# A change to a kernel

A Trainium2 kernel in raw Bass. Each change is traced through the code before it is run; then its result is given, and at the end why.

## The inputs

From the reference program:

~~~python
kernel_name = 'mk_seq_postln_d1_jaxref_r4_b56138'
_drawn_inputs = setup_inputs
def setup_inputs(seed: int=0):
    np.random.seed(seed)
    _w = jnp.asarray
    def _L0_attn_setup():
        import jax, jax.numpy as jnp
        import numpy as np
        import math
        D_MODEL = 512
        NUM_HEADS = 16
        HEAD_DIM = D_MODEL // NUM_HEADS
        key = jax.random.key(seed)
        k_x, k_wqkv, k_bqkv, k_wo, k_bo = jax.random.split(key, 5)
        B, S = (2, 512)
        scale = 1.0 / math.sqrt(D_MODEL)
        return {'x': jax.random.normal(k_x, (B, S, D_MODEL), dtype=jnp.float32), 'w_qkv': jax.random.normal(k_wqkv, (3 * D_MODEL, D_MODEL), dtype=jnp.float32) * scale, 'b_qkv': jax.random.normal(k_bqkv, (3 * D_MODEL,), dtype=jnp.float32) * 0.01, 'w_out': jax.random.normal(k_wo, (D_MODEL, D_MODEL), dtype=jnp.float32) * scale, 'b_out': jax.random.normal(k_bo, (D_MODEL,), dtype=jnp.float32) * 0.01}
    _L0_attn_in = _L0_attn_setup()
    def _L0_ffn_setup():
        import jax, jax.numpy as jnp
        import numpy as np
        ZERO_POINT = 128.0
        def _dequant(wq, scale):
            return (wq.astype(jnp.float32) - ZERO_POINT) * scale[:, None]
        key = jax.random.key(seed)
        ks = jax.random.split(key, 7)
        H, I = (512, 2048)
        B, S = (2, 512)
        hidden_state = jax.random.normal(ks[0], (B, S, H), dtype=jnp.float32)
        gate_w = jax.random.randint(ks[1], (I, H), 0, 64, dtype=jnp.int32)
        up_w = jax.random.randint(ks[2], (I, H), 0, 64, dtype=jnp.int32)
        down_w = jax.random.randint(ks[3], (H, I), 0, 64, dtype=jnp.int32)
        gate_scale = jax.random.uniform(ks[4], (I,), dtype=jnp.float32) * 0.02
        up_scale = jax.random.uniform(ks[5], (I,), dtype=jnp.float32) * 0.02
        down_scale = jax.random.uniform(ks[6], (H,), dtype=jnp.float32) * 0.02
        return {'hidden_state': hidden_state, 'gate_w': gate_w, 'gate_scale': gate_scale, 'up_w': up_w, 'up_scale': up_scale, 'down_w': down_w, 'down_scale': down_scale}
    _L0_ffn_in = _L0_ffn_setup()
    _d = {'L0_attn_x': _L0_attn_in['x'], 'L0_attn_w_qkv': _L0_attn_in['w_qkv'], 'L0_attn_b_qkv': _L0_attn_in['b_qkv'], 'L0_attn_w_out': _L0_attn_in['w_out'], 'L0_attn_b_out': _L0_attn_in['b_out'], 'L0_ffn_gate_w': _L0_ffn_in['gate_w'], 'L0_ffn_gate_scale': _L0_ffn_in['gate_scale'], 'L0_ffn_up_w': _L0_ffn_in['up_w'], 'L0_ffn_up_scale': _L0_ffn_in['up_scale'], 'L0_ffn_down_w': _L0_ffn_in['down_w'], 'L0_ffn_down_scale': _L0_ffn_in['down_scale']}
    _x0 = _d['L0_attn_x']
    _d['L0_attn_x'] = jax.random.normal(jax.random.fold_in(jax.random.key(seed), 1), (4, 512, 512), dtype=_x0.dtype)
    del _x0
    return _d
def setup_inputs(seed=0):
    import zlib
    import numpy as np
    out = dict(_drawn_inputs(seed))
    spreads = {}
    factors = {}
    for name, (base, spread) in spreads.items():
        noise = np.random.default_rng([zlib.crc32(name.encode()), seed]).standard_normal(out[name].shape)
        drawn = base * np.exp(spread * noise) if base else spread * noise
        out[name] = jnp.asarray(drawn.astype(out[name].dtype))
    for name, factor in factors.items():
        out[name] = (out[name] * factor).astype(out[name].dtype)
    return out
~~~

## The kernel

This version passes the check below. Parts that the changes do not touch are left out, as marked.

~~~python
import concourse.bass as bass
from concourse import mybir
from contextlib import ExitStack
from itertools import chain
def postln_block_kernel(nc: bass.Bass, x, w_qkv, b_qkv, w_out, b_out, gate_w, gate_scale, up_w, up_scale,
                        down_w, down_scale, out):
    F32, F32R, I32 = mybir.dt.float32, mybir.dt.float32r, mybir.dt.int32
    ALU, ACT = mybir.AluOpType, mybir.ActivationFunctionType
    P = 128
    B, S, D = x.shape
    HD = 32
    H = D // HD
    I = gate_w.shape[0]
    ND = D // P
    NT = S // P
    NI = I // P
    HG = P // HD
    NG = H // HG
    NE = 3 * D
# ... lines 20 to 22 left out
    STEPS = NT * HG
    X_STEPS = [8, 10, 12, 14]
    AHEAD = 2
# ... lines 26 to 31 stand in the diff
    STACK = 3 * HD
    STACK_DMAS = 6 * 16
    FRONT = ([("x", c) for c in range(ND)] + [("q", 0), ("k", 0)] + [("v", t) for t in range(NT)] +
             [("q", 1), ("k", 1)])
    def filling(first, ahead, g):
        jobs = [("q", g + 2), ("k", g + 2)] if ahead or g + 2 < NG else []
        if g == 0 and not first:
# ... lines 39 to 55 left out
        jobs = []
# ... lines 57 to 64 left out
    class Jobs:
# ... lines 66 to 68 left out
        def bank(self, *job):
            return self.place[job] % 2
        def done(self, *job):
            return self.batches * (PER_BATCH // 2) + self.place[job] // 2 + 1
# ... lines 73 to 75 left out
    def jobs_of(b, first, ahead):
        if first:
            return Jobs(0, batch_jobs(True, ahead), len(FRONT))
        return Jobs(b - 1, batch_jobs(False, ahead), len(FRONT) + IN_FIRST)
    def jobs_before(b):
        return Jobs(b - 1, batch_jobs(False, True), len(FRONT) + IN_FIRST - PER_BATCH)
    y1_dram = nc.dram_tensor("y1_scratch", (B * S, D), F32, kind="Internal").ap()
# ... lines 83 to 88 stand in the diff
    FIRST_PIECES = [("g", 0), ("u", 0)] + [("d", 0, t) for t in range(ND)]
    def pieces_at(i):
        r, t = i // TPR + 1, i % TPR
        return ([("g", i + 1), ("u", i + 1)] if i + 1 < NI else []) + [("d", r, t) if r < NI // TPR else ("y", t)]
    PIECES = FIRST_PIECES + [p for i in range(NI) for p in pieces_at(i)]
    WEIGHTS = [p for p in PIECES if p[0] != "y"]
    INTS = 10
    HIDS = NT
# ... lines 97 to 102 stand in the diff
    with ctx:
        def sb(name, shape, dt=F32, where=ctx):
            return where.enter_context(nc.sbuf_tensor(name, shape, dt))
        def sem(name):
            return ctx.enter_context(nc.semaphore(name))
        def sem_pair(name):
            return [sem(f"{name}{i}") for i in range(2)]
        ident = sb("ident", [P, P])
        x_tok = sb("x_tok", [P, NT, D])
# ... lines 112 to 117 stand in the diff
        ln_rstd = sb("ln_rstd", [P, NT])
        half_power = sb("half_power", [P, NT])
        att = ExitStack()
        q_stack = [sb(f"q_stack{i}", [STACK, HG, S], F32R, att) for i in range(2)]
        k_stack = [sb(f"k_stack{i}", [STACK, HG, S], F32R, att) for i in range(2)]
        wT_hi = sb("wT_hi", [P, ND, NE + D], F32R, att)
        wT_lo = sb("wT_lo", [P, ND, NE + D], F32R, att)
# ... lines 125 to 127 left out
        k_lo = sb("k_lo", [P, S], F32R, att)
        v_tok = sb("v_tok", [P, NT, D], F32, att)
        v_next = sb("v_next", [P, NT, D], F32, att)
        attT_hi = sb("attT_hi", [P, NG, S], F32R, att)
        attT_lo = sb("attT_lo", [P, NG, S], F32R, att)
        causal = sb("causal", [P, S], F32, att)
        row_max = sb("row_max", [P, NT, HG], F32, att)
# ... lines 135 to 143 stand in the diff
        P_WIDTH = [(qb + 1) * P for qb in range(NT)]
        P_FIRST = [HG * sum(P_WIDTH[:qb]) for qb in range(NT)]
        probs_sb = sb("probs_sb", [P, HG * sum(P_WIDTH)], F32, att)
        probs = [probs_sb[:, P_FIRST[qb]:P_FIRST[qb] + HG * P_WIDTH[qb]].rearrange("p (j k) -> p j k", j=HG)
                 for qb in range(NT)]
        probsT = sb("probsT", [P, 2, HG, P], F32, att)
        w_stage = [t.rearrange("p (s d) -> p s d", s=TPR) for t in
# ... lines 151 to 153 left out
        ffn = ExitStack()
        w_int = sb("w_int", [P, INTS, D], I32, ffn)
        w_shift = sb("w_shift", [P, SHIFTS, D], F32, ffn)
# ... lines 157 to 159 left out
        d_scaled = sb("d_scaled", [P, NT, D], F32, ffn)
        gateT = sb("gateT", [P, ND, I], F32R, ffn)
        upT = sb("upT", [P, ND, I], F32R, ffn)
        downT = sb("downT", [P, NI, D], F32R, ffn)
        yT_next = sb("yT_next", [P, ND, S], F32, ffn)
        silu = sb("silu", [P, 2, S], F32, ffn)
        hid = sb("hid", [P, 2, S], F32, ffn)
# ... lines 167 to 172 stand in the diff
        gate_acc, up_acc, down_acc = bank[0:4:2], bank[1:4:2], bank[4:8]
        piece_bank = [gate_acc[1], up_acc[1]]
        consts_ready = sem("consts_ready")
        pool_step = sem("pool_step")
        bias_loaded = sem("bias_loaded")
        w_first = [sem(f"w_first{s}") for s in range(TPR)]
# ... lines 179 to 185 left out
        pj_full = sem_pair("pj_full")
        pj_drained = sem_pair("pj_drained")
# ... lines 188 to 204 left out
        stat_done = sem("stat_done")
        mv_done = sem("mv_done")
        var_done = sem("var_done")
# ... lines 208 to 213 stand in the diff
        piece_full = sem("piece_full")
        fw_placed = sem("fw_placed")
        yT_kept = sem("yT_kept")
        y_loaded = sem("y_loaded")
        r_loaded = sem("r_loaded")
        yT_full = sem("yT_full")
        yT_hi_done = sem("yT_hi_done")
        yT_done = sem("yT_done")
        gate_full = sem("gate_full")
        up_full = sem("up_full")
        silu_done = sem("silu_done")
        hid_done = sem("hid_done")
        hid_hi_done = sem("hid_hi_done")
        hid_ready = sem("hid_ready")
        down_full = sem("down_full")
        d_done = sem("d_done")
# ... lines 230 to 236 left out
        def wait_alone(eng, sem, value):
            value = eng.to_reg(value) if not isinstance(value, int) else value
            eng.wait_ge(consts_ready, 1)
            eng.wait_ge(sem, value)
        def turns_of(ahead):
            return TURNS if ahead else list(range(NI))
# ... lines 243 to 253 stand in the diff
                return yT_kept, piece[1] + 1
            return fw_placed, WEIGHTS.index(piece) + 1
        def evict_block(eng, parity, b, n, copy):
# ... lines 257 to 262 stand in the diff
        def by_row(wT, first):
            return wT[:, :, bass.ds(first, P)].rearrange("p c (d j) -> p c j d", j=HG)
        block = ctx.enter_context(nc.Block())
        @block.sync
        def _(sp):
            def load_w(r):
                src = w_qkv[r * TPR * P:(r + 1) * TPR * P, :] if r < NE // (TPR * P) else w_out
                sp.dma_start(w_stage[r], src.rearrange("(s p) d -> p s d", p=P)).then_inc(w_loaded[r], 16)
            for s in range(TPR):
                sp.dma_start(w_stage[0][:, s, :], w_qkv[s * P:(s + 1) * P, :]).then_inc(w_first[s], 16)
            load_w(1)
            sp.dma_start(x_tok[:, :, :], x_v[0]).then_inc(x_loaded, 16)
            with nc.allow_non_contiguous_dma(reason="a bias per partition"):
                for j in range(HG):
                    sp.dma_start(bias_qk[j:P:HG, :],
                                 b_qkv[0:2 * D].rearrange("(c j d) -> j d c", j=HG, d=HD)[j]).then_inc(bias_loaded, 16)
            sp.dma_start(bias_v[:, :], b_qkv[2 * D:3 * D].partition_broadcast(P)).then_inc(bias_loaded, 16)
            sp.dma_start(bias_o[:, :], b_out.partition_broadcast(P)).then_inc(bias_loaded, 16)
            for r in range(2, NROUND):
                load_w(r)
            sp.wait_ge(w_full, NROUND * TPR)
            sp.dma_start(z_tok[:, :, :], x_v[0]).then_inc(z_loaded, 16)
            def stack(jobs, b, r):
                wait_alone(sp, pj_drained[jobs.bank("k", r)], jobs.done("k", r))
                if r >= 2:
                    wait_alone(sp, score_full, b * (UNITS * HG) + (r - 1) * (NT * HG))
                for n, (qs, ks) in enumerate(((q_hi, k_hi), (q_hi, k_lo), (q_lo, k_hi))):
                    to = slice(HD * n, HD * (n + 1))
                    sp.dma_start(q_stack[r % 2][to, :, :].bitcast(F32), qs[:, :].bitcast(F32)).then_inc(stacked, 16)
                    sp.dma_start(k_stack[r % 2][to, :, :].bitcast(F32), ks[:, :].bitcast(F32)).then_inc(stacked, 16)
            stack(front_jobs, 0, 0)
            stack(front_jobs, 0, 1)
            def store_y1(b):
# ... lines 296 to 303 stand in the diff
                    sp.wait_ge(y1_stored, 16 * NT)
                    sp.dma_start(x_tok[:, :, :], y1_v[0]).then_inc(x_loaded, 16)
                for g in range(NG):
                    if ("k", g + 2) in jobs.place:
                        stack(jobs, b, g + 2)
                    if g == 0 and not first:
                        store_y1(b - 1)
# ... lines 311 to 316 stand in the diff
            batch(B - 1, False, False)
            def load_piece(m):
                kind, n = WEIGHTS[m][:2]
                if m >= INTS:
                    sp.wait_ge(fw_shifted, m - INTS + 1)
                src = gate_v[n] if kind == "g" else up_v[n] if kind == "u" else down_v[n, WEIGHTS[m][2]]
                sp.dma_start(w_int[:, m % INTS, :], src).then_inc(fw_loaded[m % INTS], 16)
            sp.wait_ge(score_full, B * UNITS * HG)
            for m in range(INTS):
                load_piece(m)
            with nc.allow_non_contiguous_dma(reason="a scale per partition"):
# ... lines 328 to 336 stand in the diff
            store_y1(B - 1)
            sp.wait_ge(y1_stored, 16 * B * NT)
            sp.dma_start(z_tok[:, :, :], y1_v[0]).then_inc(r_loaded, 16)
            def store_out(b):
                for t in range(NT):
                    wait_alone(sp, out_done, b * NT + t + 1)
                    sp.dma_start(of_batch(out_v, b)[:, t, :], z_tok[:, t, :]).then_inc(out_stored, 16)
            def ffn_batch(b, ahead):
                if ahead:
                    wait_alone(sp, yT_kept, b * ND)
                    sp.dma_start(x_tok[:, :, :], of_batch(y1_v, b + 1)).then_inc(y_loaded, 16)
                store_out(b - 1)
                wait_alone(sp, out_stored, b * (16 * NT))
                sp.dma_start(z_tok[:, :, :], of_batch(y1_v, b)).then_inc(r_loaded, 16)
# ... lines 351 to 356 left out
        def _(pool):
# ... lines 358 to 377 left out
                nc.gpsimd.tensor_tensor(attT_lo[:, g, :], attT[:, :], attT_hi[:, g, :].bitcast(F32),
                                        ALU.subtract).then_inc(att_ready, 1)
            def batch(b, first):
# ... lines 381 to 387 stand in the diff
                    if u == NORM_AT and not first:
                        apply_norm(b - 1)
                    if u == UNITS - NT:
                        pool.wait_ge(z_loaded, b * 16 + 16)
                        for t in range(NT):
                            last = nc.gpsimd.tensor_tensor(z_tok[:, t, :], z_tok[:, t, :], bias_o[:, :], ALU.add)
                        last.then_inc(res_ready, 1)
                att_lo(b, NG - 1)
# ... lines 396 to 401 stand in the diff
            for t in range(NT):
                pool.wait_ge(var2_done, B + t)
# ... lines 404 to 406 left out
        def _(act):
            act.wait_ge(consts_ready, 1)
            nc.scalar.activation(ln_rstd[:, :], half_power[:, :], ACT.Exp).then_inc(pT_evicted[0], 1)
            with act.Fori(0, NROUND // 2) as r:
                for s in range(TPR):
                    act.wait_ge(w_full, r * TPR + s + 1)
# ... lines 413 to 486 left out
                att_hi(jobs, b, NG - 1)
            batch(0, True, True)
            with act.Fori(1, B - 1) as b:
                batch(b, False, True)
            batch(B - 1, False, False)
            def evict_piece(n):
                act.wait_ge(piece_full, n + 1)
                nc.scalar.activation(piece_place(PIECES[n]), piece_bank[n % 2][:, :].rearrange("p (c e) -> p c e", c=TPR),
                                     ACT.Copy).then_inc(piece_evicted(PIECES[n])[0], 1)
            def gate_out(b, i, bank):
                act.wait_ge(gate_full, b * NI + i + 1)
                nc.scalar.activation(silu[:, i % 2, :], bank[:, :], ACT.Silu,
                                     scale=g_scale[:, i:i + 1]).then_inc(silu_done, 1)
            def hidden_hi(b, i):
                act.wait_ge(hid_done, b * NI + i + 1)
                nc.scalar.activation(hid_hi[:, i % HIDS, :], hid[:, i % 2, :], ACT.Copy).then_inc(hid_hi_done, 1)
            def y_hi(b):
                act.wait_ge(up_full, (b + 1) * NI)
                for c in range(ND):
                    act.wait_ge(yT_kept, b * ND + c + 1)
                    nc.scalar.activation(xT_hi[:, c, :], yT_next[:, c, :], ACT.Copy).then_inc(yT_hi_done, 1)
            for n in range(len(FIRST_PIECES)):
                evict_piece(n)
            act.wait_ge(scales_loaded, 48)
            n = len(FIRST_PIECES)
            for i in range(NI):
                gate_out(0, i, gate_acc[0])
                evict_piece(n)
                hidden_hi(0, i)
                for m in range(1, len(pieces_at(i))):
                    evict_piece(n + m)
                n += len(pieces_at(i))
            y_hi(0)
            def ffn_batch(b, ahead):
                turns = turns_of(ahead)
                for n, i in enumerate(turns):
                    if isinstance(i, tuple):
                        for c in (i[1], i[1] + 1):
                            act.wait_ge(yT_full, (b - 1) * ND + c + 1)
                            nc.scalar.activation(yT_next[:, c, :], (gate_acc, up_acc)[c % 2][n % 2][:, :],
                                                 ACT.Copy).then_inc(yT_kept, 1)
                    else:
                        gate_out(b, i, gate_acc[n % 2])
                        hidden_hi(b, i)
                if ahead:
                    y_hi(b)
            with act.Fori(1, B - 1) as b:
                ffn_batch(b, True)
            ffn_batch(B - 1, False)
# ... lines 536 to 541 stand in the diff
                    first = r * (TPR * P) + s * P
                    dve.wait_ge(w_hi_done, r * TPR + s + 1)
                    nc.vector.tensor_tensor(by_row(wT_lo, first),
                                            w_bank[s][:, :].rearrange("p (c j d) -> p c j d", c=ND, j=HG),
                                            by_row(wT_hi, first).bitcast(F32), ALU.subtract).then_inc(w_free, 1)
            dve.wait_ge(bias_loaded, 16 * (HG + 2))
            dve.wait_ge(consts_ready, 1)
            def x_lo(jobs, count, c):
                dve.wait_ge(x_hi_done, count + c + 1)
                nc.vector.tensor_tensor(xT_lo[:, c, :], pj[jobs.bank("x", c)][:, :], xT_hi[:, c, :].bitcast(F32),
                                        ALU.subtract).then_inc(pj_drained[jobs.bank("x", c)], 1)
# ... lines 553 to 612 left out
            def outputs(jobs, kind, b, t):
                dve.wait_ge(pj_full[jobs.bank(kind, t)], jobs.done(kind, t))
                if t == 0:
                    dve.wait_ge(res_ready, b + 1)
                nc.vector.tensor_tensor(z_tok[:, t, :], pj[jobs.bank(kind, t)][:, :], z_tok[:, t, :],
                                        ALU.add).then_inc(pj_drained[jobs.bank(kind, t)], 1)
                dve.wait_ge(pj_drained[jobs.bank(kind, t)], jobs.done(kind, t))
                statistics(b, t, stat_done, mv_done)
            def shift_piece(m):
                dve.wait_ge(fw_loaded[m % INTS], 16 * (m // INTS + 1))
                if m >= SHIFTS:
                    dve.wait_ge(piece_full, PIECES.index(WEIGHTS[m - SHIFTS]) + 1)
                nc.vector.tensor_scalar(w_shift[:, m % SHIFTS, :], w_int[:, m % INTS, :], -ZERO_POINT, None,
                                        ALU.add).then_inc(fw_shifted, 1)
            def take(jobs, b, over):
                for kind, n in over:
                    if kind == "v":
# ... lines 630 to 635 stand in the diff
                    g, qb = divmod(u, NT)
                    for j in range(HG):
# ... lines 638 to 647 left out
                        for kind, n in over.get(u * HG + j, []):
                            if kind in "qk":
# ... lines 650 to 664 stand in the diff
            with dve.Fori(1, B - 1) as b:
                batch(b, False, True)
            batch(B - 1, False, False)
            def hidden(b, i, bank):
                dve.wait_ge(up_full, b * NI + i + 1)
                dve.wait_ge(silu_done, b * NI + i + 1)
                nc.vector.scalar_tensor_tensor(out=hid[:, i % 2, :], in0=bank[:, :], scalar=u_scale[:, i:i + 1],
                                               in1=silu[:, i % 2, :], op0=ALU.mult, op1=ALU.mult).then_inc(hid_done, 1)
                dve.wait_ge(hid_hi_done, b * NI + i + 1)
                nc.vector.tensor_tensor(hid_lo[:, i % HIDS, :], hid[:, i % 2, :], hid_hi[:, i % HIDS, :].bitcast(F32),
                                        ALU.subtract).then_inc(hid_ready, 1)
            def y_lo(b):
                for c in range(ND):
                    dve.wait_ge(yT_hi_done, b * ND + c + 1)
# ... lines 679 to 712 left out
            def ffn_batch(b, ahead):
                steps = finish(b - 1)
                for n, i in enumerate(turns_of(ahead)):
                    if not isinstance(i, tuple):
                        hidden(b, i, up_acc[n % 2])
                        next(steps, None)
                if ahead:
                    y_lo(b)
                    for t in range(NT):
                        drain_down(b, t)
# ... lines 723 to 735 left out
        def _(pe):
            pe.wait_ge(consts_ready, 1)
            def transpose_weights(r):
                for s in range(TPR):
# ... lines 740 to 742 left out
                    for c in range(ND):
                        last = nc.tensor.transpose(w_bank[s][:, c * P:(c + 1) * P], w_stage[r][:, s, c * P:(c + 1) * P],
# ... lines 745 to 750 left out
            def transpose_x(jobs, b, c):
                if c == 0:
                    pe.wait_ge(x_loaded, b * 16 + 16)
                acc = bank_for(jobs, "x", c)
                for t in range(NT):
                    last = nc.tensor.transpose(acc[:, t * P:(t + 1) * P], x_tok[:, t, c * P:(c + 1) * P], ident[:, :])
                last.then_inc(pj_full[jobs.bank("x", c)], 1)
            def project(jobs, x_jobs, r):
                for n, kind in enumerate("qk"):
                    acc = bank_for(jobs, kind, r)
                    e = slice(n * D + r % NG * P, n * D + (r % NG + 1) * P)
                    for c in range(ND):
                        if x_jobs is not None and n == 0:
                            pe.wait_ge(pj_drained[x_jobs.bank("x", c)], x_jobs.done("x", c))
                        first, final = c == 0, c == ND - 1
# ... lines 766 to 769 left out
                        last = nc.tensor.matmul(acc[:, :], wT_lo[:, c, e], xT_hi[:, c, :], start=False, stop=final)
# ... lines 771 to 773 left out
            def project_values(jobs, t):
                acc = bank_for(jobs, "v", t)
                tok = slice(t * P, (t + 1) * P)
                for c in range(ND):
                    for n, (a, w) in enumerate(((xT_hi, wT_hi), (xT_hi, wT_lo), (xT_lo, wT_hi))):
                        last = nc.tensor.matmul(acc[:, :], a[:, c, tok], w[:, c, 2 * D:3 * D], start=c == 0 and n == 0,
# ... lines 780 to 793 left out
            def transpose_block(b, u, kb):
# ... lines 795 to 797 left out
                for j in range(HG):
                    if kb == 0:
                        pe.wait_ge(exp_done, (b * UNITS + u) * HG + j + 1)
                    last = nc.tensor.transpose(pT[n % 2][:, j * P:(j + 1) * P], probs[qb][:, j, kb * P:(kb + 1) * P],
                                               ident[:, :])
                last.then_inc(pT_full, 1)
            def weighted_values(jobs, first, b, u, kb):
                n = block_of(u, kb)
                g, qb = divmod(u, NT)
                if qb == 0 and not (first and g < 2):
                    old, r = (jobs, g - 2) if g >= 2 else (jobs_before(b), g - 2 + NG)
                    pe.wait_ge(pj_drained[old.bank("r", r)], old.done("r", r))
# ... lines 810 to 812 left out
                for j in range(HG):
                    h = g * HG + j
                    last = nc.tensor.matmul(pv_acc[g % 2][j * HD:(j + 1) * HD, qb * P:(qb + 1) * P],
                                            v_tok[:, kb, h * HD:(h + 1) * HD], probsT[:, n % 2, j, :],
                                            start=kb == 0, stop=kb == qb)
                if qb == NT - 1 and kb == qb:
                    last.then_inc(pv_full, 1)
            def transpose_inverse(jobs, b, g):
                acc = bank_for(jobs, "r", g)
# ... lines 822 to 828 stand in the diff
            for c in range(ND):
                transpose_x(front_jobs, 0, c)
            pe.wait_ge(w_free, NROUND // 2 * TPR)
# ... lines 832 to 835 left out
            pe.wait_ge(w_free, NROUND * TPR)
# ... lines 837 to 846 left out
            def project_out(jobs, kind, b, t):
                acc = bank_for(jobs, kind, t)
                tok = slice(t * P, (t + 1) * P)
                for c in range(NG):
                    if t == 0:
                        pe.wait_ge(att_ready, b * NG + c + 1)
                    for n, (a, w) in enumerate(((attT_hi, wT_hi), (attT_hi, wT_lo), (attT_lo, wT_hi))):
                        last = nc.tensor.matmul(acc[:, :], a[:, c, tok], w[:, c, NE:NE + D], start=c == 0 and n == 0,
# ... lines 855 to 858 left out
            def batch(b, first, ahead):
                jobs = jobs_of(b, first, ahead)
                waiting = None
                for u in range(UNITS):
# ... lines 863 to 868 left out
                    for j in range(HG):
# ... lines 870 to 874 left out
                        if waiting:
                            weighted_values(jobs, first, b, *waiting)
# ... lines 877 to 883 left out
                weighted_values(jobs, first, b, *waiting)
# ... lines 885 to 887 left out
                            pass
            batch(0, True, True)
# ... lines 890 to 990 stand in the diff
    import numpy as _np
    import concourse.bacc as _bacc
# ... lines 993 to 1005 left out
~~~

## The check

Each version is built for the chip and then run in the instruction-level simulator with its race detector on. The run must end, and the outputs must be finite and agree with the reference within bounds. A version can fail by a data race, a semaphore race, a deadlock, NaN or inf, wrong values, a read of memory that it has not written, or a refusal by the build. The simulator fills memory that was never written with NaN and refuses most reads of bytes that still belong to an earlier tile.

## Change 1, to the kernel above

~~~diff
--- before.py
+++ after.py
@@ -26,6 +26,7 @@
     SCALE = float(HD) ** -0.5
     EPS = 1e-5
     ZERO_POINT = 128.0
+    EXACT = 4096
     FLOOR = -3.0e38
     TPR = 4
     NROUND = (NE + D) // (P * TPR)
@@ -83,6 +84,9 @@
     x_v = x.rearrange("b (t p) d -> b p t d", p=P)
     y1_v = y1_dram.rearrange("(b t p) d -> b p t d", p=P, t=NT)
     out_v = out.rearrange("b (t p) d -> b p t d", p=P)
+    assert NI // TPR == B
+    scan_v = [w.rearrange("(r t p) c -> r p t c", p=P, t=TPR) for w in (gate_w, up_w)] + [
+        down_w.rearrange("(t p) (r c) -> r p t c", p=P, c=TPR * P)]
     gate_v = gate_w.rearrange("(i p) d -> i p d", p=P)
     up_v = up_w.rearrange("(i p) d -> i p d", p=P)
     down_v = down_w.rearrange("(t p) (r c) -> r t p c", p=P, c=TPR * P)
@@ -97,6 +101,8 @@
     SHIFTS = 4
     TURNS = list(range(9)) + [("y", 0)] + list(range(9, 12)) + [("y", 2)] + list(range(12, NI))
     LAST = B - 1
+    SCAN_UNITS = [10, 13]
+    SCANS = len(scan_v) * TPR
     def of_batch(view, b):
         return view[bass.ds(b, 1)].rearrange("o p t d -> (o p) t d")
     ctx = ExitStack()
@@ -112,6 +118,9 @@
         xT_hi = sb("xT_hi", [P, ND, S], F32R)
         xT_lo = sb("xT_lo", [P, ND, S], F32R)
         z_tok = sb("z_tok", [P, NT, D])
+        scan_rows = sb("scan_rows", [P, 1])
+        scan_top = sb("scan_top", [1, 1])
+        wide_weights = sb("wide_weights", [1, 1], I32)
         ln_stat = sb("ln_stat", [P, NT, 6])
         ln_mv = sb("ln_mv", [P, NT, 2])
         ln_var = sb("ln_var", [P, NT])
@@ -135,9 +144,10 @@
         neg_max = sb("neg_max", [P, NT, HG], F32, att)
         row_sum = sb("row_sum", [P, NT, HG], F32, att)
         inv_sum = sb("inv_sum", [P, 2, NT, HG], F32, att)
-        inv_wide = sb("inv_wide", [P, 2, NT, HG, HD], F32, att)
+        inv_wide = sb("inv_wide", [P, NT + 1, HG, HD], F32, att)
         invT = sb("invT", [P, S], F32, att)
         attT = sb("attT", [P, S], F32, att)
+        scan_or = sb("scan_or", [P, TPR * P], I32, att)
         bias_qk = sb("bias_qk", [P, 2 * NG], F32, att)
         bias_v = sb("bias_v", [P, D], F32, att)
         bias_o = sb("bias_o", [P, D], F32, att)
@@ -167,6 +177,12 @@
         hid_hi = sb("hid_hi", [P, HIDS, S], F32R, ffn)
         hid_lo = sb("hid_lo", [P, HIDS, S], F32R, ffn)
         ffn.close()
+        raw = ExitStack()
+        sb("ahead_of_weights", [P, (INTS + SHIFTS + 1 + NT) * D + 2 * NI], F32, raw)
+        gateT_raw = sb("gateT_raw", [P, ND, I], F32, raw)
+        upT_raw = sb("upT_raw", [P, ND, I], F32, raw)
+        downT_raw = sb("downT_raw", [P, NI, D], F32, raw)
+        raw.close()
         bank = [ctx.enter_context(nc.psum_tensor(f"bank{i}", [P, 512], F32)) for i in range(8)]
         pj, score, pT, pv_acc = bank[0:2], bank[2:4], bank[4:6], bank[6:8]
         w_bank = bank[2:6]
@@ -208,6 +224,11 @@
         rstd_done = sem("rstd_done")
         y1_done = sem("y1_done")
         y1_stored = sem("y1_stored")
+        scan_loaded = sem("scan_loaded")
+        scanned = sem("scanned")
+        scan_bits = sem("scan_bits")
+        scan_top_done = sem("scan_top_done")
+        scan_done = sem("scan_done")
         scales_loaded = sem("scales_loaded")
         fw_loaded = [sem(f"fw_loaded{i}") for i in range(INTS)]
         fw_shifted = sem("fw_shifted")
@@ -243,11 +264,11 @@
         def piece_place(piece):
             kind, n = piece[:2]
             if kind == "g":
-                return gateT[:, :, n * P:(n + 1) * P]
+                return gateT_raw[:, :, n * P:(n + 1) * P]
             if kind == "u":
-                return upT[:, :, n * P:(n + 1) * P]
+                return upT_raw[:, :, n * P:(n + 1) * P]
             if kind == "d":
-                return downT[:, TPR * n:TPR * (n + 1), piece[2] * P:(piece[2] + 1) * P]
+                return downT_raw[:, TPR * n:TPR * (n + 1), piece[2] * P:(piece[2] + 1) * P]
             return yT_next[:, n, :].rearrange("p (t q) -> p t q", t=NT)
         def piece_evicted(piece):
             if piece[0] == "y":
@@ -257,6 +278,8 @@
             eng.wait_ge(pT_full, b * (NG * BLOCKS) + n + 1)
             copy(probsT[:, n % 2, :, :], pT[parity][:, :].rearrange("p (j q) -> p j q", j=HG)).then_inc(
                 pT_evicted[parity], 1)
+        def wide_place(g, qb):
+            return qb if qb else NT * (g % 2)
         def block_of(u, kb):
             g, qb = divmod(u, NT)
             return g * BLOCKS + qb * (qb + 1) // 2 + kb
@@ -296,8 +319,14 @@
                 for t in range(NT):
                     wait_alone(sp, y1_done, b * NT + t + 1)
                     sp.dma_start(of_batch(y1_v, b)[:, t, :], z_tok[:, t, :]).then_inc(y1_stored, 16)
+            def load_scan(b, k):
+                if k > 0:
+                    wait_alone(sp, scanned, b * SCANS + k * TPR)
+                sp.dma_start(x_tok[:, :, :].bitcast(I32), of_batch(scan_v[k], b)).then_inc(scan_loaded, 16)
             def batch(b, first, ahead):
                 jobs = jobs_of(b, first, ahead)
+                if not first:
+                    wait_alone(sp, scanned, b * SCANS)
                 if ahead:
                     sp.dma_start(x_tok[:, :, :], of_batch(x_v, b + 1)).then_inc(x_loaded, 16)
                 else:
@@ -311,6 +340,11 @@
                     if g == 1 and not first:
                         wait_alone(sp, y1_stored, b * (16 * NT))
                         sp.dma_start(z_tok[:, :, :], of_batch(x_v, b)).then_inc(z_loaded, 16)
+                    if g == 1:
+                        for c in range(ND - 2, ND):
+                            wait_alone(sp, pj_full[jobs.bank("x", c)], jobs.done("x", c))
+                    if g >= 1:
+                        load_scan(b, g - 1)
             batch(0, True, True)
             with sp.Fori(1, B - 1) as b:
                 batch(b, False, True)
@@ -328,9 +362,7 @@
                 sp.dma_start(g_scale[:, :], gate_scale.rearrange("(c p) -> p c", p=P)).then_inc(scales_loaded, 16)
                 sp.dma_start(u_scale[:, :], up_scale.rearrange("(c p) -> p c", p=P)).then_inc(scales_loaded, 16)
             sp.dma_start(d_scale[:, :], down_scale.partition_broadcast(P)).then_inc(scales_loaded, 16)
-            last_jobs = jobs_of(B - 1, False, False)
-            for c in range(ND - 2, ND):
-                sp.wait_ge(pj_full[last_jobs.bank("x", c)], last_jobs.done("x", c))
+            sp.wait_ge(scanned, B * SCANS)
             sp.dma_start(x_tok[:, :, :], y1_v[1]).then_inc(y_loaded, 16)
             for m in range(INTS, len(WEIGHTS)):
                 load_piece(m)
@@ -381,7 +413,7 @@
                 for u in range(UNITS):
                     g, qb = divmod(u, NT)
                     wait_alone(pool, inv_done, b * UNITS + u + 1)
-                    nc.gpsimd.tensor_copy(inv_wide[:, g % 2, qb, :, :],
+                    nc.gpsimd.tensor_copy(inv_wide[:, wide_place(g, qb), :, :],
                                           inv_sum[:, g % 2, qb, :].unsqueeze(2).broadcast_to((P, HG, HD))).then_inc(inv_widened, 1)
                     if g > 0 and qb == 0:
                         att_lo(b, g - 1)
@@ -396,6 +428,10 @@
             batch(0, True)
             with pool.Fori(1, B) as b:
                 batch(b, False)
+            pool.wait_ge(scan_bits, 3)
+            nc.gpsimd.tensor_reduce(scan_top[:, :], scan_rows[:, :], mybir.AxisListType.XYZWC, ALU.max).then_inc(scan_top_done, 1)
+            pool.wait_ge(scan_top_done, 1)
+            nc.gpsimd.tensor_scalar(wide_weights[:, :], scan_top[:, :], 0.0, None, ALU.is_gt).then_inc(scan_done, 1)
             apply_norm(B - 1)
             with pool.Fori(0, B - 1) as b:
                 root(b, var2_done, rstd2_done)
@@ -536,6 +572,7 @@
         @block.vector
         def _(dve):
             nc.vector.memset(ln_stat[:, :, :], 0.0).then_inc(pT_evicted[1], 1)
+            nc.vector.memset(scan_or[:, :], 0).then_inc(scan_bits, 1)
             nc.vector.memset(ln_mv[:, :, :], 0.0).then_inc(d_done, 1)
             with dve.Fori(0, NROUND // 2) as r:
                 for s in range(TPR):
@@ -630,6 +667,12 @@
                         values(jobs, n)
                     if kind == "o":
                         outputs(jobs, kind, b - 1, n)
+            def scan(b, n):
+                dve.wait_ge(scan_loaded, (b * len(scan_v) + n // TPR + 1) * 16)
+                if n or not (isinstance(b, int) and b == 0):
+                    wait_alone(dve, scanned, b * SCANS + n)
+                nc.vector.tensor_tensor(scan_or[:, :], scan_or[:, :], x_tok[:, n % TPR, :].bitcast(I32),
+                                        ALU.bitwise_or).then_inc(scanned, 1)
             def batch(b, first, ahead):
                 jobs, over = jobs_of(b, first, ahead), filled(first, ahead)
                 for u in range(UNITS):
@@ -650,15 +693,24 @@
                                 qk_lo(jobs, b, kind, n)
                         if g == NG - 3 and s - 1 in X_STEPS:
                             x_lo(jobs, (b + 1) * ND, X_STEPS.index(s - 1))
+                        if u in SCAN_UNITS:
+                            scan(b, SCAN_UNITS.index(u) * TPR + j)
                     if ahead or u + AHEAD < UNITS:
                         negate_max(b, u + AHEAD)
                     if u == NORM_AT - 1 and not first:
                         variance(b - 1, mv_done, var_done)
                 take(jobs, b, over.get(UNITS * HG, []))
                 normalise(jobs, b, NG - 1)
+                for n in range(len(SCAN_UNITS) * TPR, SCANS):
+                    scan(b, n)
                 if not ahead:
                     for m in range(SHIFTS):
                         shift_piece(m)
+                    dve.wait_ge(scanned, B * SCANS)
+                    nc.vector.tensor_scalar(scan_or[:, :], scan_or[:, :], EXACT.bit_length() - 1, None,
+                                            ALU.logical_shift_right).then_inc(scan_bits, 1)
+                    dve.wait_ge(scan_bits, 2)
+                    nc.vector.tensor_reduce(scan_rows[:, :], scan_or[:, :], mybir.AxisListType.X, ALU.max).then_inc(scan_bits, 1)
                     for t in range(NT):
                         outputs(jobs, "f", b, t)
             batch(0, True, True)
@@ -822,7 +874,7 @@
                 pe.wait_ge(inv_widened, b * UNITS + (g + 1) * NT)
                 for qb in range(NT):
                     last = nc.tensor.transpose(acc[:, qb * P:(qb + 1) * P],
-                                               inv_wide[:, g % 2, qb, :, :].rearrange("p j d -> p (j d)"), ident[:, :])
+                                               inv_wide[:, wide_place(g, qb), :, :].rearrange("p j d -> p (j d)"), ident[:, :])
                 last.then_inc(pj_full[jobs.bank("r", g)], 1)
             for r in range(NROUND // 2):
                 transpose_weights(r)
@@ -890,101 +942,108 @@
             with pe.Fori(1, B - 1) as b:
                 batch(b, False, True)
             batch(B - 1, False, False)
-            last_jobs = jobs_of(B - 1, False, False)
-            def transpose_y(b, c, acc):
-                if c == 0:
-                    pe.wait_ge(y_loaded, b * 16)
-                for t in range(NT):
-                    last = nc.tensor.transpose(acc[:, t * P:(t + 1) * P], x_tok[:, t, c * P:(c + 1) * P], ident[:, :])
-                return last
-            def transpose_piece(n):
-                piece = PIECES[n]
-                if n >= 2:
-                    pe.wait_ge(*piece_evicted(PIECES[n - 2]))
-                acc = piece_bank[n % 2]
-                if piece[0] == "y":
-                    transpose_y(1, piece[1], acc).then_inc(piece_full, 1)
-                    return
-                m = WEIGHTS.index(piece)
-                pe.wait_ge(fw_shifted, m + 1)
-                for c in range(TPR):
-                    last = nc.tensor.transpose(acc[:, c * P:(c + 1) * P], w_shift[:, m % SHIFTS, c * P:(c + 1) * P],
-                                               ident[:, :])
-                last.then_inc(piece_full, 1)
-            def gate_up(b, i, n, arrived):
-                cols = slice(i * P, (i + 1) * P)
-                for kind, w, acc, full in (("g", gateT, gate_acc, gate_full), ("u", upT, up_acc, up_full)):
-                    if isinstance(b, int) and b == 0:
-                        pe.wait_ge(*piece_evicted((kind, i)))
-                    for c in range(ND):
-                        if i == 0 and kind == "g":
-                            arrived(c)
-                        nc.tensor.matmul(acc[n][:, :], w[:, c, cols], xT_hi[:, c, :], start=c == 0, stop=False)
-                        last = nc.tensor.matmul(acc[n][:, :], w[:, c, cols], xT_lo[:, c, :], start=False, stop=c == ND - 1)
-                    last.then_inc(full, 1)
-            def down_block(b, i, t):
-                tok = slice(t * P, (t + 1) * P)
-                nc.tensor.matmul(down_acc[t][:, :], hid_hi[:, i % HIDS, tok], downT[:, i, :], start=i == 0, stop=False)
-                return nc.tensor.matmul(down_acc[t][:, :], hid_lo[:, i % HIDS, tok], downT[:, i, :], start=False,
-                                        stop=i == NI - 1)
-            def down(b, i):
-                pe.wait_ge(hid_ready, b * NI + i + 1)
-                if i == 0:
-                    pe.wait_ge(d_done, b * NT + 1)
-                for t in range(NT):
-                    last = down_block(b, i, t)
-                last.then_inc(down_full, 1)
-            for t in range(NT - 2, NT):
-                pe.wait_ge(pj_drained[last_jobs.bank("f", t)], last_jobs.done("f", t))
-            n = 0
-            for piece in FIRST_PIECES:
-                transpose_piece(n)
-                n += 1
-            for i in range(NI):
-                if i >= 1:
-                    pe.wait_ge(hid_done, i)
-                gate_up(0, i, 0, lambda c: pe.wait_ge(pj_drained[last_jobs.bank("x", c)], last_jobs.done("x", c)))
-                for piece in pieces_at(i)[:-1]:
+            def ffn(w_gate, w_up, w_down, form):
+                last_jobs = jobs_of(B - 1, False, False)
+                def transpose_y(b, c, acc):
+                    if c == 0:
+                        pe.wait_ge(y_loaded, b * 16)
+                    for t in range(NT):
+                        last = nc.tensor.transpose(acc[:, t * P:(t + 1) * P], x_tok[:, t, c * P:(c + 1) * P], ident[:, :])
+                    return last
+                def transpose_piece(n):
+                    piece = PIECES[n]
+                    if n >= 2:
+                        pe.wait_ge(*piece_evicted(PIECES[n - 2]))
+                    acc = piece_bank[n % 2]
+                    if piece[0] == "y":
+                        transpose_y(1, piece[1], acc).then_inc(piece_full, 1)
+                        return
+                    m = WEIGHTS.index(piece)
+                    pe.wait_ge(fw_shifted, m + 1)
+                    for c in range(TPR):
+                        last = nc.tensor.transpose(acc[:, c * P:(c + 1) * P], w_shift[:, m % SHIFTS, c * P:(c + 1) * P],
+                                                   ident[:, :])
+                    last.then_inc(piece_full, 1)
+                def gate_up(b, i, n, arrived):
+                    cols = slice(i * P, (i + 1) * P)
+                    for kind, w, acc, full in (("g", w_gate, gate_acc, gate_full), ("u", w_up, up_acc, up_full)):
+                        if isinstance(b, int) and b == 0:
+                            pe.wait_ge(*piece_evicted((kind, i)))
+                        for c in range(ND):
+                            if i == 0 and kind == "g":
+                                arrived(c)
+                            nc.tensor.matmul(acc[n][:, :], w[:, c, cols], form(xT_hi[:, c, :]), start=c == 0, stop=False)
+                            last = nc.tensor.matmul(acc[n][:, :], w[:, c, cols], form(xT_lo[:, c, :]), start=False, stop=c == ND - 1)
+                        last.then_inc(full, 1)
+                def down_block(b, i, t):
+                    tok = slice(t * P, (t + 1) * P)
+                    nc.tensor.matmul(down_acc[t][:, :], form(hid_hi[:, i % HIDS, tok]), w_down[:, i, :], start=i == 0, stop=False)
+                    return nc.tensor.matmul(down_acc[t][:, :], form(hid_lo[:, i % HIDS, tok]), w_down[:, i, :], start=False,
+                                            stop=i == NI - 1)
+                def down(b, i):
+                    pe.wait_ge(hid_ready, b * NI + i + 1)
+                    if i == 0:
+                        pe.wait_ge(d_done, b * NT + 1)
+                    for t in range(NT):
+                        last = down_block(b, i, t)
+                    last.then_inc(down_full, 1)
+                for t in range(NT - 2, NT):
+                    pe.wait_ge(pj_drained[last_jobs.bank("f", t)], last_jobs.done("f", t))
+                n = 0
+                for piece in FIRST_PIECES:
                     transpose_piece(n)
                     n += 1
-                if i >= 1:
-                    if (i - 1) % TPR == 0:
-                        pe.wait_ge(*piece_evicted(("d", (i - 1) // TPR, ND - 1)))
-                    down(0, i - 1)
-                transpose_piece(n)
-                n += 1
-            down(0, NI - 1)
-            pe.wait_ge(yT_kept, ND)
-            def ffn_batch(b, ahead):
-                turns = turns_of(ahead)
-                for n, i in enumerate(turns):
-                    if n >= 2:
-                        before = turns[n - 2]
-                        if isinstance(before, tuple):
-                            pe.wait_ge(yT_kept, b * ND + before[1] + 2)
-                        else:
-                            pe.wait_ge(hid_done, b * NI + before + 1)
-                    if isinstance(i, tuple):
-                        for c in (i[1], i[1] + 1):
-                            transpose_y(b + 1, c, (gate_acc, up_acc)[c % 2][n % 2]).then_inc(yT_full, 1)
-                        continue
-                    gate_up(b, i, n % 2, lambda c: pe.wait_ge(yT_done, (b - 1) * ND + c + 1))
-                    if i >= 1 and (ahead or i - 1 < NI - NT):
-                        down(b, i - 1)
-                if ahead:
-                    down(b, NI - 1)
-            with pe.Fori(1, B - 1) as b:
-                ffn_batch(b, True)
-            ffn_batch(B - 1, False)
-            for t in range(2):
-                for i in range(NI - NT, NI - 1):
-                    pe.wait_ge(hid_ready, LAST * NI + i + 1)
-                    down_block(LAST, i, t)
-            pe.wait_ge(hid_ready, LAST * NI + NI)
-            for t in range(NT):
-                for i in range(NI - 1 if t < 2 else NI - NT, NI):
-                    last = down_block(LAST, i, t)
-                last.then_inc(down_full, 1)
+                for i in range(NI):
+                    if i >= 1:
+                        pe.wait_ge(hid_done, i)
+                    gate_up(0, i, 0, lambda c: pe.wait_ge(pj_drained[last_jobs.bank("x", c)], last_jobs.done("x", c)))
+                    for piece in pieces_at(i)[:-1]:
+                        transpose_piece(n)
+                        n += 1
+                    if i >= 1:
+                        if (i - 1) % TPR == 0:
+                            pe.wait_ge(*piece_evicted(("d", (i - 1) // TPR, ND - 1)))
+                        down(0, i - 1)
+                    transpose_piece(n)
+                    n += 1
+                down(0, NI - 1)
+                pe.wait_ge(yT_kept, ND)
+                def ffn_batch(b, ahead):
+                    turns = turns_of(ahead)
+                    for n, i in enumerate(turns):
+                        if n >= 2:
+                            before = turns[n - 2]
+                            if isinstance(before, tuple):
+                                pe.wait_ge(yT_kept, b * ND + before[1] + 2)
+                            else:
+                                pe.wait_ge(hid_done, b * NI + before + 1)
+                        if isinstance(i, tuple):
+                            for c in (i[1], i[1] + 1):
+                                transpose_y(b + 1, c, (gate_acc, up_acc)[c % 2][n % 2]).then_inc(yT_full, 1)
+                            continue
+                        gate_up(b, i, n % 2, lambda c: pe.wait_ge(yT_done, (b - 1) * ND + c + 1))
+                        if i >= 1 and (ahead or i - 1 < NI - NT):
+                            down(b, i - 1)
+                    if ahead:
+                        down(b, NI - 1)
+                with pe.Fori(1, B - 1) as b:
+                    ffn_batch(b, True)
+                ffn_batch(B - 1, False)
+                for t in range(2):
+                    for i in range(NI - NT, NI - 1):
+                        pe.wait_ge(hid_ready, LAST * NI + i + 1)
+                        down_block(LAST, i, t)
+                pe.wait_ge(hid_ready, LAST * NI + NI)
+                for t in range(NT):
+                    for i in range(NI - 1 if t < 2 else NI - NT, NI):
+                        last = down_block(LAST, i, t)
+                    last.then_inc(down_full, 1)
+            pe.wait_ge(scan_done, 1)
+            wide = pe.value_load(wide_weights[0:1, 0:1], min_val=0, max_val=1)
+            with pe.If(wide < 1):
+                ffn(gateT, upT, downT, lambda operand: operand)
+            with pe.If(wide > 0):
+                ffn(gateT_raw, upT_raw, downT_raw, lambda operand: operand.bitcast(F32))
 _INS = ['L0_attn_x', 'L0_attn_w_qkv', 'L0_attn_b_qkv', 'L0_attn_w_out', 'L0_attn_b_out', 'L0_ffn_gate_w',
         'L0_ffn_gate_scale', 'L0_ffn_up_w', 'L0_ffn_up_scale', 'L0_ffn_down_w', 'L0_ffn_down_scale']
 def kernel(**inputs):
~~~

### Trace

1. The diff in order.
 - `EXACT = 4096`, `scan_v` (three weight views of four slabs each), `SCAN_UNITS = [10, 13]`, `SCANS = 12`.
 - New SBUF: `scan_rows`, `scan_top`, `wide_weights`, and `scan_or` (2048 bytes per partition). `inv_wide` goes from 2*NT slots to NT + 1, indexed by `wide_place`.
 - A third allocation stack, `raw`, names `gateT_raw`, `upT_raw`, `downT_raw`. `piece_place` now points to these F32 names.
 - Five semaphores: `scan_loaded`, `scanned`, `scan_bits`, `scan_top_done`, `scan_done`.
 - SP: `load_scan` puts weights into `x_tok`; new waits on `pj_full` and `scanned`; the old post-batch `pj_full` wait goes.
 - Pool: a cross-partition max and a compare. DVE: a memset, 48 ORs, a shift, a reduce.
 - PE: the FFN becomes `ffn(...)`, traced twice under two `If` blocks on a loaded value.

2. Shapes: B = 4, NT = ND = NG = HG = TPR = 4, NI = 16, UNITS = 16. `gate_w` is 2048x512 and gives r = 4, p = 128, t = 4, c = 512. `down_w` is 512x2048 and gives t = 4, r = 4, c = 512. Each slab is [128, 4, 512] int32, exactly `x_tok` bitcast. `NI // TPR == B` is 4 == 4. Twelve scans per batch cover three slabs of four rows.

3. Space, in bytes per partition. att: stacks 32768, wT 65536, q/k hi/lo 8192 (three of the four declarations are left out), v 16384, attT hi/lo 16384, causal 2048, small rows 320, inv_wide 5*4*32*4 = 2560, invT, attT and scan_or 6144, biases 4128, probs 20480, probsT 4096. Sum 179040. Permanent: ident 512, x_tok 8192, xT 16384, z_tok 8192, and a few hundred small bytes, about 33500. Total about 212540 against about 208 KiB. It fits narrowly; the shrink of `inv_wide` gives back 1536 of the 2048 that `scan_or` takes.

4. Do the raw names sit on the F32R names? `ahead_of_weights` is (10 + 4 + 1 + 4)*512 + 32 words = 39040 bytes. The ffn stack before `gateT` has w_int 20480, w_shift 8192, scales (left out, two of 64 and one of 2048 by their use) and d_scaled 8192: 39040. All three weights then have equal sizes in the same order, so addresses agree. ACT writes `gateT_raw`; the narrow branch reads those bytes as `gateT`. The writer's waits, `piece_evicted(("g", i))` and so on, are still in `gate_up` and before the calls of `down`, so bytes are written before the read. Integers 0..63 minus 128 need few mantissa bits, so an unrounded F32 write holds the same value as a rounded one. Whether a builder check follows names or addresses is not printed; it remains a residual doubt.

5. `inv_wide`: can Pool overwrite slot 1 for group g while PE still transposes group g-1 from it? Pool at (g, qb 0) writes slot 0 or 4, alternating, then runs `att_lo(b, g - 1)`, which reads `attT` and `attT_hi` of g-1. Those are products of the normalisation that consumes the inverse transposed from `inv_wide`. Only afterwards does qb = 1 write slot 1. At batch end `att_lo(b, NG - 1)` stands before the next batch. Slot 0 at g = 2 was last read at g = 0, long closed. The wait line within `att_lo` is left out, but its operands require that order.

6. `x_tok` reuse. At g = 1 SP waits `pj_full` for x columns 2 and 3. PE matmuls complete in program order, as the Trainium skill's TensorE page states, so columns 0 and 1 are read too. Slab 0 loads there, slab 1 at g = 2 after `scanned >= 12b + 4`, slab 2 at g = 3 after 12b + 8. The next batch's x load waits 12b. After batch 3, `scanned >= 48` precedes the y1 load and covers the removed `pj_full` waits, since slab loads of batch 3 followed those. DVE's waits: b = 0, n = 0 gives 16; b = 1, n = 4 gives (3 + 1 + 1)*16 = 80; b = 3, n = 11 gives 192. One DMA at a time is outstanding on `scan_loaded`, which avoids the shared-semaphore hazard that the Trainium skill's DMA page describes.

7. Deadlock? DVE at u = 10 needs slab 0. SP first does stack r = 3 (scores of units 0..7), then the y1 wait and z load, then the x wait. `x_lo` falls in group 1, steps 8..14 plus one, before u = 10. The y1 wait needs `variance` at NORM_AT - 1; NORM_AT is left out, while the "o" jobs belong to group 0. Slab 1 at u = 13 comes after `stack(b, 4)`, needing score_full 64b + 48 and k 4 drained, a group 2 job. Slab 2 follows `stack(b, 5)`, needing all 64 scores and k 5; DVE takes scans 8..11 only after `take` and `normalise`. No cycle appears.

8. `scan_or` on DVE: the memset precedes the first OR without its own wait. Is it landed? The weight rounds run between: DVE `w_free` increments feed PE, whose results feed ACT and return as DVE waits. This chain orders the memset long before u = 10. Later ORs wait `scanned` for the previous one. The shift waits 48; the reduce waits `scan_bits >= 2` (memset plus shift, both DVE in order); Pool waits 3.

9. `scan_or` lies at att offset 148288, under `silu` and `hid`. Those are written after `gate_full`, hence after PE passes `scan_done`, which follows the reduce. The first four `shift_piece` calls write at 20480..28672, clear of it.

10. Pool and PE: Pool reads SBUF only, legal. The wait on `scan_top_done` separates two dependent Pool instructions. All data is under 64, so the shift by 12 yields 0, max 0, `is_gt` gives 0. An immediate encoded as a float pattern would saturate to 0 as well. DVE posts `scan_bits` 3 before the "f" outputs, and Pool posts `scan_done` before `apply_norm(B - 1)`; PE has already issued the "f" projections. PE then takes only `wide < 1`, running the old stream with `form` as identity, so each increment occurs once. The wide branch uses F32 for both operands, so its dtypes agree.

11. Weighing: no certain fault remains. Riskiest is the F32R read of bytes written under the raw name, closed by equal offsets and the `piece_evicted` waits; the space margin and a builder check on F32R or `If` stay as lesser doubts. The forecast is a pass.

Verdict before the run: it passes the check (chance of passing: 75 in 100).

### Result

The version read memory that it had not written, or went out of bounds.

~~~text
RuntimeError: Attempt to read data for sbuf tensor gateT (id: 53) accessed memory that's potentially conflicting with
  - gateT_raw (line 111, 
~~~

## Trying a fix

The message, which is cut, refuses a read through `gateT` because its bytes conflict with `gateT_raw`. In the change, `evict_piece` on ACT always writes the places returned by `piece_place`, now the raw names. With every weight below 64, `wide_weights` is 0, so PE takes `wide < 1` and reads `gateT`, which nothing writes. Equal offsets and the `piece_evicted` waits, on which step 4 relied, order the bytes but do not make one name the other's written data. The `return gateT_raw` line set it off; `upT_raw` and `downT_raw` have the same slip. A repair must make writer and reader use one name and dtype per branch. Branching ACT on the same flag does that, restores the F32R writes of the passing version, and keeps the unrounded F32 path.

~~~diff
--- before.py
+++ after.py
@@ -262,12 +262,12 @@
         def turns_of(ahead):
             return TURNS if ahead else list(range(NI))
-        def piece_place(piece):
+        def piece_place(piece, w_gate, w_up, w_down):
             kind, n = piece[:2]
             if kind == "g":
-                return gateT_raw[:, :, n * P:(n + 1) * P]
+                return w_gate[:, :, n * P:(n + 1) * P]
             if kind == "u":
-                return upT_raw[:, :, n * P:(n + 1) * P]
+                return w_up[:, :, n * P:(n + 1) * P]
             if kind == "d":
-                return downT_raw[:, TPR * n:TPR * (n + 1), piece[2] * P:(piece[2] + 1) * P]
+                return w_down[:, TPR * n:TPR * (n + 1), piece[2] * P:(piece[2] + 1) * P]
             return yT_next[:, n, :].rearrange("p (t q) -> p t q", t=NT)
         def piece_evicted(piece):
@@ -526,7 +526,7 @@
                 batch(b, False, True)
             batch(B - 1, False, False)
-            def evict_piece(n):
+            def evict_piece(n, weights):
                 act.wait_ge(piece_full, n + 1)
-                nc.scalar.activation(piece_place(PIECES[n]), piece_bank[n % 2][:, :].rearrange("p (c e) -> p c e", c=TPR),
+                nc.scalar.activation(piece_place(PIECES[n], *weights), piece_bank[n % 2][:, :].rearrange("p (c e) -> p c e", c=TPR),
                                      ACT.Copy).then_inc(piece_evicted(PIECES[n])[0], 1)
             def gate_out(b, i, bank):
@@ -542,15 +542,22 @@
                     act.wait_ge(yT_kept, b * ND + c + 1)
                     nc.scalar.activation(xT_hi[:, c, :], yT_next[:, c, :], ACT.Copy).then_inc(yT_hi_done, 1)
-            for n in range(len(FIRST_PIECES)):
-                evict_piece(n)
-            act.wait_ge(scales_loaded, 48)
-            n = len(FIRST_PIECES)
-            for i in range(NI):
-                gate_out(0, i, gate_acc[0])
-                evict_piece(n)
-                hidden_hi(0, i)
-                for m in range(1, len(pieces_at(i))):
-                    evict_piece(n + m)
-                n += len(pieces_at(i))
+            def first_ffn(*weights):
+                for n in range(len(FIRST_PIECES)):
+                    evict_piece(n, weights)
+                act.wait_ge(scales_loaded, 48)
+                n = len(FIRST_PIECES)
+                for i in range(NI):
+                    gate_out(0, i, gate_acc[0])
+                    evict_piece(n, weights)
+                    hidden_hi(0, i)
+                    for m in range(1, len(pieces_at(i))):
+                        evict_piece(n + m, weights)
+                    n += len(pieces_at(i))
+            act.wait_ge(scan_done, 1)
+            wide = act.value_load(wide_weights[0:1, 0:1], min_val=0, max_val=1)
+            with act.If(wide < 1):
+                first_ffn(gateT, upT, downT)
+            with act.If(wide > 0):
+                first_ffn(gateT_raw, upT_raw, downT_raw)
             y_hi(0)
             def ffn_batch(b, ahead):
~~~

ACT and PE now select from the same `wide_weights`, so the narrow run writes and reads only the F32R names, with every increment once. ACT waits for `scan_done` at a point where PE would already hold it back, so no cycle is added, and no SBUF space is taken. The remaining risks are the value load and `If` on ACT, activation tables across the branches, and a later fault that the refused read hid. A pass is more likely than not. Chance of passing: 73 in 100.

The patched version passed the check.

The run confirms that ACT's narrow writes and PE's narrow reads now agree, and that `value_load` and `If` build and run on ACT. With weights in 0..63 the wide branch, `gateT_raw` included, was not executed, nor was the patched version run on a chip. The patch cures the mismatch and keeps the whole change; its price is that ACT's `first_ffn` stands twice in the program. In either branch it should leave the same bytes in the same places as before, so it answers the check's rule of names rather than a fault expected on a chip. For this refusal only the name had to agree, not the dtype as the try says: in the version that passes, DVE reads the F32R tensor `xT_hi` through `xT_hi[:, c, :].bitcast(F32)`.

## Why change 1 failed

The rule, as the message applies the stated check, is that bytes belong to the tensor under whose name they were last written. Before the change, `piece_place` returned the same three F32R tensors that PE's matmuls read, so writer and reader shared name and dtype without any branch.

On a chip the narrow branch would likely have read right values (not run): the two stacks put the weights at equal offsets, and the `piece_evicted` waits order write before read. Integers from -128 to -65 are small enough that an F32 copy should hold what the F32R copy would.

The trace in hindsight. Step 4 found the place but did not settle it: "Whether a builder check follows names or addresses is not printed". The stated check already made this the likely answer on the simulator's side, since it refuses most reads of bytes that still belong to an earlier tile. The diff showed that after `piece_place` changed, no printed line wrote `gateT`, `upT` or `downT`, while the branch taken for weights in 0..63 read all three.

Step 10 was right that PE's narrow branch is the old stream with "`form` as identity", but it did not ask whether the tensors which that stream reads still had their writer. Step 11 ranked this read as the riskiest and still called it "closed by equal offsets and the `piece_evicted` waits"; that, and its "no certain fault remains", were false for this check.

The byte counts of steps 3 and 9 recount correctly, with the left-out declarations inferred from use. The patched version passed with the scan, its waits and the new `inv_wide` slots unchanged, so the refused read hid no second fault that this check finds on the narrow branch.

To carry over. When a change adds a second SBUF name over the same bytes and moves the writer to it, check for every branch that each tensor read was written under that same name; equal addresses and ordered waits do not satisfy this simulator.
